# A change to a kernel

A Trainium2 kernel in raw Bass. Each change is traced through the code before it is run; then its result is given, and at the end why.

## The inputs

From the reference program:

~~~python
kernel_name = 'mk_gnn_preln_d1_gnn_r32_729cb2'
~~~

The reference program's inputs, by name, type and shape:

~~~text
x: float32 [3125, 160]
src: int32 [50000]
dst: int32 [50000]
edge_attr_4: float32 [50000, 4]
node_vec1: float32 [3125, 1]
L0_gnn_wm000: float32 [64, 1, 64]
L0_gnn_wm011: float32 [64, 1, 32]
L0_gnn_wm101: float32 [32, 1, 32]
L0_gnn_wm110: float32 [32, 1, 64]
L0_gnn_lm0: float32 [64, 64]
L0_gnn_lm1: float32 [32, 32]
L0_gnn_wu000: float32 [64, 64, 64]
L0_gnn_wu011: float32 [64, 32, 32]
L0_gnn_wu101: float32 [32, 64, 32]
L0_gnn_wu110: float32 [32, 32, 64]
L0_gnn_lu0: float32 [64, 64]
L0_gnn_lu1: float32 [32, 32]
~~~

## The kernel

This version passes the check below. Parts that the changes do not touch are left out, as marked.

~~~python
from contextlib import ExitStack
import numpy as np
import concourse.bass as bass
from concourse import mybir
def gnn_layer(nc, x, src, dst, edge_attr, wm000, wm011, wm101, wm110, lm0, lm1,
              wu000, wu011, wu101, wu110, lu0, lu1, out):
    f32, i32 = mybir.dt.float32, mybir.dt.int32
    ALU, ACT, AX = mybir.AluOpType, mybir.ActivationFunctionType, mybir.AxisListType
    N, D = x.shape
    E = src.shape[0]
    M0, M1 = lm0.shape[0], lm1.shape[0]
    V = 3 * M1
    P = 128
    NB = 25
    B = N // NB
    assert B * NB == N and B <= P and M0 + V == D
    EC = -(-E // P)
    TAIL = E - (P - 1) * EC
    assert 0 < TAIL <= EC
    SC = 17
    NSC = EC // SC
    assert NSC * SC == EC
    REC = 6
    GT = 2
    GE = GT * P
    NG = (E - NB) // GE + NB
    NSLOT = 8
    NPART = 4
    AHEAD = 3
    NT = NG * GT
    DUMP = P * NT
    NPAD = P * EC - E
    GH, GD, GR, GV = 0, D, 2 * D, 2 * D + 3 * M0
    GW = GV + M1
    HALF = GW // 2
    NCH = -(-GW // P)
    GREST = GW - (NCH - 1) * P
    MAGIC = 12582912.0
    FAN_M = M0 + M1
    FAN0 = M0 * M0 + M1 * M1
    FAN1 = 2 * M0 * M1
    C3 = 1.0 / np.sqrt(3.0)
    C0 = M0 * M0 // P
    C1 = M1 * M1 // P
    NC = C0 + C1
    TQ = 4
    HC = 16
    VA = M0 - 2 * HC
    NTC = NC - HC
    NQ = NTC // TQ
    assert 2 * M0 == P and NQ * TQ == NTC and VA % (2 * TQ) == 0
    h_dram = nc.dram_tensor("h_dram", (N, D), f32, kind="Internal").ap()
    t011_dram = nc.dram_tensor("t011_dram", (NB, B, M1 * M1), f32, kind="Internal").ap()
    h0t_dram = nc.dram_tensor("h0t_dram", (NB, M0, B), f32, kind="Internal").ap()
    rec_dram = nc.dram_tensor("rec_dram", (P * NT + NPAD, REC), f32, kind="Internal").ap()
    ctx = ExitStack()
    with ctx:
        def sb(name, shape, dt=f32):
            return ctx.enter_context(nc.sbuf_tensor(name, shape, dt))
        def sem(name):
            return ctx.enter_context(nc.semaphore(name))
        hx_sb = sb("hx_sb", [B, NB, D])
        G = sb("G", [P, NB, 2, HALF])
        ident = sb("ident", [P, P])
        Wm = sb("Wm", [P, NCH, D])
        W0 = sb("W0", [P, NC, M0])
        W101 = sb("W101", [M0, M1, M1])
        gblk_i = sb("gblk_i", [P, NG], i32)
        s = {n: sem(n) for n in (
            "nodes_loaded", "edges_loaded", "attrs_loaded", "zero_sent", "weights_loaded", "edge_memset",
            "consts_made", "weights_zeroed", "weights_scaled", "v", "counts_ready", "prefix_ready",
            "blocks_ready", "local_begun", "rows_ready", "h_ready", "h_stored", "var_ready", "std_ready", "scatters_begun", "staged0", "staged1",
            "scattered0", "scattered1", "G_zeroed")}
        hp = {n: sem(n) for n in (
            "h_staged", "h_transposed", "h_copied", "T011_ready", "T011_staged", "T011_stored",
            "linear_ready", "linear_added", "h0T_stored")}
        n_weights, loads, n_scaled = [], [], []
        EARLY = SC
        NEXT = 4 * SC
        HB = (NB + 1) // 2
        assert (NB + 1) * (NEXT - EARLY) <= HB * EC
        ZB = -(-NT * REC // GW)
        early = ExitStack()
        def eb(name, shape, dt=f32):
            return early.enter_context(nc.sbuf_tensor(name, shape, dt))
        h_sb = eb("h_sb", [B, NB, D])
        src_i = eb("src_i", [P, EC], i32)
        dst_i = eb("dst_i", [P, EC], i32)
        ea = eb("ea", [P, EC, 4])
        src_f = eb("src_f", [P, EC])
# ... lines 91 to 110 left out
        big = early.enter_context(nc.sbuf_tensor("one_hot_blocks", [P, NB + 1, EC], f32))
        scan = early.enter_context(nc.sbuf_tensor("running_places", [P, HB, EC], f32))
        tst = scan[0:B, :, :].rearrange("p b t -> p (b t)")[:, 0:M1 * M1]
        cps_bank = early.enter_context(nc.psum_tensor("count_prefix", [P, 512], f32))
        cps = cps_bank[:, 0:2 * (NB + 1)].rearrange("p (i b) -> p i b", i=2)
        psH = early.enter_context(nc.psum_tensor("psH", [P, 512], f32))
        psL = early.enter_context(nc.psum_tensor("psL", [P, 512], f32))
        psT0 = early.enter_context(nc.psum_tensor("psT0", [P, 2, 512], f32))
        with early, nc.Block() as block:
            @block.sync
            def _(sp):
# ... lines 122 to 138 left out
                def rows(r0, n, c0, w):
                    done = 0
                    while done < n:
                        c, p = divmod(r0 + done, P)
                        m = min(n - done, P - p)
                        sp.dma_start(Wm[p:p + m, c, c0:c0 + w.shape[1]], w[done:done + m, :]).then_inc(wl, 16)
                        done += m
                        loads.append(1)
# ... lines 147 to 167 left out
                sp.dma_start(h_dram.rearrange("(b p) f -> p b f", p=B), h_sb[:, :, :]).then_inc(s["h_stored"], 16)
                sp.sem_inc(hp["h0T_stored"], 16)
                sp.sem_inc(hp["T011_stored"], 16)
                with sp.Fori(0, NB) as b:
                    sp.wait_ge(hp["h_copied"], 2 * b + 2)
# ... lines 173 to 181 left out
            def _(pool):
                pool.memset(src_i[96:P, TAIL:EC], N).then_inc(s["edge_memset"], 1)
                pool.memset(dst_i[96:P, TAIL:EC], 0).then_inc(s["edge_memset"], 1)
                pool.memset(ea[96:P, TAIL:EC, :], 0.0).then_inc(s["edge_memset"], 1)
                pool.wait_ge(s["edge_memset"], 3)
                pool.memset(G[:, 0:ZB, :, :], 0.0).then_inc(s["consts_made"], 1)
                pool.memset(ones[:, :], 1.0).then_inc(s["consts_made"], 1)
                pool.memset(lower[:, :], 0.0).then_inc(s["consts_made"], 1)
                pool.memset(ident[:, :], 0.0).then_inc(s["consts_made"], 1)
                pool.wait_ge(s["consts_made"], 4)
                pool.affine_select(out=lower[:, :], in_=lower[:, :], compare_op=ALU.is_ge, fill=1.0,
                                   base=0, pattern=[[-1, P]], channel_multiplier=1).then_inc(s["consts_made"], 1)
                pool.affine_select(out=ident[:, :], in_=ident[:, :], compare_op=ALU.not_equal, fill=1.0,
                                   base=0, pattern=[[-1, P]], channel_multiplier=1).then_inc(s["consts_made"], 1)
                pool.iota(gidx[:, :], pattern=[[1, NG]], base=0, channel_multiplier=0,
                          allow_small_or_imprecise_dtypes=True).then_inc(s["consts_made"], 1)
                pool.wait_ge(s["consts_made"], 7)
                pool.memset(Wm[:, :, :], 0.0).then_inc(s["weights_zeroed"], 1)
                pool.memset(L1[:, :], 0.0).then_inc(s["weights_zeroed"], 1)
                pool.memset(G[:, ZB:NB, :, :], 0.0).then_inc(s["G_zeroed"], 1)
                pool.wait_ge(s["zero_sent"], 16)
                def step(t, slot):
                    pool.wait_ge(s[f"staged{slot}"], 4 * (t // 2 + 1))
                    for j in range(SC):
                        pool.indirect_dma_start(rec_dram, bass.IndirectOffsetOnAxis(ap=stage_row[:, slot, j:j + 1], axis=0),
                                                stage[:, slot, j, :], None).then_inc(s[f"scattered{slot}"], 16)
                with pool.Fori(0, NSC // 2) as i:
                    for slot in range(2):
                        pool.wait_ge(s[f"staged{slot}"], 4 * i + 4)
                        pool.sem_inc(s["scatters_begun"], 1)
                        for j in range(SC):
                            pool.indirect_dma_start(
                                rec_dram, bass.IndirectOffsetOnAxis(ap=stage_row[:, slot, j:j + 1], axis=0),
                                stage[:, slot, j, :], None).then_inc(s[f"scattered{slot}"], 16)
                for t in range(NSC // 2 * 2, NSC):
                    step(t, t % 2)
                pool.wait_ge(s["scattered0"], 16 * SC * ((NSC + 1) // 2))
                pool.wait_ge(s["scattered1"], 16 * SC * (NSC // 2))
            @block.scalar
            def _(act):
                act.wait_ge(s["blocks_ready"], 1)
                act.activation(local[:, :], blk[:, :], ACT.Copy, scale=-float(B), bias=1.0).then_inc(s["local_begun"], 1)
                act.wait_ge(s["attrs_loaded"], 32)
                act.wait_ge(s["edges_loaded"], 64)
                act.wait_ge(s["rows_ready"], 1)
                def step(c0, slot, value):
                    act.wait_ge(s[f"scattered{slot}"], value) if value is not None else None
                    cols = bass.ds(c0, SC)
                    act.activation(stage_row[:, slot, :], row_f[:, cols], ACT.Copy).then_inc(s[f"staged{slot}"], 1)
                    act.activation(stage[:, slot, :, 0], local[:, cols], ACT.Copy).then_inc(s[f"staged{slot}"], 1)
                    act.activation(stage[:, slot, :, 1].bitcast(i32), dst_i[:, cols], ACT.Copy
                                   ).then_inc(s[f"staged{slot}"], 1)
                    act.activation(stage[:, slot, :, 2:6], ea[:, cols, :], ACT.Copy).then_inc(s[f"staged{slot}"], 1)
                step(0, 0, None)
                act.wait_ge(s["rows_ready"], 2)
                step(SC, 1, None)
                step(2 * SC, 0, 16 * SC)
                step(3 * SC, 1, 16 * SC)
                act.wait_ge(s["var_ready"], 1)
                act.activation(mv[:, 3, :], mv[:, 1, :], ACT.Sqrt).then_inc(s["std_ready"], 1)
                act.wait_ge(s["weights_loaded"], 16 * n_weights[0])
                ws = s["weights_scaled"]
                n_scaled.append(0)
                def scaled(ap, c):
                    n_scaled[0] += 1
                    act.activation(ap, ap, ACT.Copy, scale=float(c)).then_inc(ws, 1)
                def scaled_rows(r0, n, c0, w, c):
                    done = 0
                    while done < n:
                        q, p = divmod(r0 + done, P)
                        m = min(n - done, P - p, P if p == 0 else 2 * M1 if p == 2 * M1 else M1)
                        scaled(Wm[p:p + m, q, c0:c0 + w], c)
                        done += m
                scaled_rows(GH, M0, 0, M0, 1 / np.sqrt(M0))
                scaled_rows(GD, M0, 0, M0, 1 / np.sqrt(FAN_M))
                scaled_rows(GV, M1, 0, M0, C3 / np.sqrt(FAN_M))
                for k in range(3):
                    scaled_rows(GH + M0 + k * M1, M1, M0 + k * M1, M1, 1 / np.sqrt(M1))
                    scaled_rows(GD + M0 + k * M1, M1, M0 + k * M1, M1, 1 / np.sqrt(FAN_M))
                    scaled_rows(GR + k * M0, M0, M0 + k * M1, M1, 1 / np.sqrt(FAN_M))
                scaled(W0[:, 0:C0, :], 1 / np.sqrt(FAN0))
                scaled(W0[:, C0:NC, :], C3 / np.sqrt(FAN0))
                scaled(W011[:, :, :], 1 / np.sqrt(FAN1))
                scaled(W101[:, :, :], 1 / np.sqrt(FAN1))
                scaled(L0[:, :], 1 / np.sqrt(M0))
                scaled(L1[:, :], 1 / np.sqrt(M1))
                act.wait_ge(s["rows_ready"], 3)
                with act.Fori(2, NSC // 2) as i:
                    for slot in range(2):
                        step(i * (2 * SC) + slot * SC, slot, i * (16 * SC))
                for t in range(NSC // 2 * 2, NSC):
                    step(t * SC, t % 2, 16 * SC * (t // 2))
            @block.tensor
            def _(pe):
                pe.wait_ge(s["consts_made"], 7)
                pe.wait_ge(s["counts_ready"], 1)
                pe.matmul(cps[:, 0, :], lower[:, :], cnt[:, :], start=True, stop=True)
                pe.matmul(cps[:, 1, :], ones[:, :], cnt[:, :], start=True, stop=True).then_inc(s["prefix_ready"], 1)
                pe.wait_ge(s["weights_scaled"], n_scaled[0])
                idn = ident[0:B, 0:B]
                with pe.Fori(0, NB) as b:
                    pe.wait_ge(hp["h_staged"], b + 1)
                    pe.transpose(psH[0:V, B:2 * B], hst[:, M0:D], idn)
                    pe.transpose(psH[0:M0, 0:B], hst[:, 0:M0], idn).then_inc(hp["h_transposed"], 1)
                    pe.wait_ge(hp["h_copied"], 2 * b + 2)
                    pe.wait_ge(hp["T011_staged"], b + 1)
                    for i in range(2):
                        last = pe.matmul(psT0[0:B, i, :], h0T[:, :],
                                         W011[:, i * 16:(i + 1) * 16, :].rearrange("p v w -> p (v w)"),
                                         start=True, stop=True)
                    last.then_inc(hp["T011_ready"], 1)
                    pe.wait_ge(hp["linear_added"], 2 * b + 2)
                    pe.matmul(psL[0:B, M0:D], h1T[:, :], L1[:, :], start=True, stop=True)
                    pe.matmul(psL[0:B, 0:M0], h0T[:, :], L0[:, :], start=True, stop=True
                              ).then_inc(hp["linear_ready"], 1)
            @block.vector
            def _(dve):
                n = [0]
                def link(ins):
                    n[0] += 1
                    ins.then_inc(s["v"], 1)
                    dve.wait_ge(s["v"], n[0])
                dve.wait_ge(s["edges_loaded"], 64)
                link(dve.tensor_copy(src_f[:, :], src_i[:, :]))
                link(dve.tensor_scalar(t1[:, :], src_f[:, :], 1.0 / B, 0.5 / B - 0.5, ALU.mult, ALU.add))
                link(dve.tensor_scalar(t2[:, :], t1[:, :], MAGIC, None, ALU.add))
                link(dve.tensor_scalar(blk[:, :], t2[:, :], -MAGIC, None, ALU.add))
                dve.sem_inc(s["blocks_ready"], 1)
                for b in range(NB + 1):
                    ins = dve.tensor_scalar(big[:, b, :], blk[:, :], float(b), 0.0, ALU.is_equal, ALU.add,
# ... lines 312 to 314 left out
                dve.wait_ge(s["v"], n[0])
                dve.sem_inc(s["counts_ready"], 1)
                dve.wait_ge(s["local_begun"], 1)
                link(dve.tensor_tensor(local[:, :], src_f[:, :], local[:, :], ALU.add))
                dve.wait_ge(s["prefix_ready"], 1)
                ceil0, ceil1, ngr, incl, first, base = (small[:, i, :] for i in range(6))
                link(dve.tensor_scalar(ceil0, cps[:, 1, :], 1.0 / GE, 0.5 - 0.5 / GE, ALU.mult, ALU.add))
                link(dve.tensor_scalar(ceil1, ceil0, MAGIC, None, ALU.add))
                link(dve.tensor_scalar(ngr, ceil1, -MAGIC, None, ALU.add))
# ... lines 324 to 326 left out
                link(dve.memset(first[:, NB:NB + 1], float(NG)))
                link(dve.scalar_tensor_tensor(base, first, float(GE), cps[:, 0, :], ALU.mult, ALU.add))
                def rank_columns(c0, c1, held):
                    w, cs = c1 - c0, slice(c0, c1)
                    places = scan[:, :, :].rearrange("p b t -> p (b t)")[:, 0:held * w].rearrange(
                        "p (b t) -> p b t", b=held)
                    for b0 in range(0, NB + 1, held):
                        for b in range(b0, b0 + held):
                            start = base if c0 == 0 else carry
                            ins = dve.tensor_tensor_scan(places[:, b - b0, :], big[:, b, cs], big[:, b, cs],
                                                         start[:, b:b + 1], ALU.add, ALU.bypass)
# ... lines 338 to 340 left out
                        if c1 < EC:
                            link(dve.tensor_copy(carry[:, b0:b0 + held], places[:, :, w - 1]))
                        link(dve.tensor_tensor(big[:, b0:b0 + held, cs], big[:, b0:b0 + held, cs], places, ALU.mult))
                    link(dve.tensor_reduce(t2[:, cs], big[:, :, cs].rearrange("p b t -> p t b"), AX.X, ALU.add))
                    link(dve.tensor_scalar(src_f[:, cs], t2[:, cs], -1.0, None, ALU.add))
                    link(dve.tensor_scalar(t1[:, cs], src_f[:, cs], 1.0 / P, 0.5 / P - 0.5, ALU.mult, ALU.add))
                    link(dve.tensor_scalar(t2[:, cs], t1[:, cs], MAGIC, None, ALU.add))
                    link(dve.tensor_scalar(t1[:, cs], t2[:, cs], -MAGIC, None, ALU.add))
                    link(dve.scalar_tensor_tensor(t2[:, cs], t1[:, cs], -float(P), src_f[:, cs],
                                                  ALU.mult, ALU.add))
                    link(dve.scalar_tensor_tensor(row_f[:, cs], t2[:, cs], float(NT), t1[:, cs], ALU.mult, ALU.add))
                    link(dve.tensor_scalar(t1[:, cs], blk[:, cs], float(NB), None, ALU.is_equal))
                    link(dve.tensor_scalar(t2[:, cs], src_f[:, cs], float(DUMP - NG * GE), None, ALU.add))
                    link(dve.tensor_tensor(t2[:, cs], t2[:, cs], row_f[:, cs], ALU.subtract))
                    link(dve.tensor_tensor(t2[:, cs], t2[:, cs], t1[:, cs], ALU.mult))
                    link(dve.tensor_tensor(row_f[:, cs], row_f[:, cs], t2[:, cs], ALU.add))
                    dve.sem_inc(s["rows_ready"], 1)
                rank_columns(0, EARLY, NB + 1)
                rank_columns(EARLY, NEXT, NB + 1)
# ... lines 360 to 364 left out
                def each(a):
                    return a.unsqueeze(2).broadcast_to([B, NB, D])
                link(dve.tensor_reduce(mv[:, 0, :], xv, AX.X, ALU.add))
                link(dve.tensor_scalar(mv[:, 0, :], mv[:, 0, :], 1.0 / D, None, ALU.mult))
                link(dve.tensor_tensor(xc, xv, each(mv[:, 0, :]), ALU.subtract))
                link(dve.tensor_tensor(sq, xc, xc, ALU.mult))
                link(dve.tensor_reduce(mv[:, 1, :], sq, AX.X, ALU.add))
                link(dve.tensor_scalar(mv[:, 1, :], mv[:, 1, :], 1.0 / D, 1e-5, ALU.mult, ALU.add))
                dve.sem_inc(s["var_ready"], 1)
                dve.wait_ge(s["std_ready"], 1)
                link(dve.reciprocal(mv[:, 2, :], mv[:, 3, :]))
                link(dve.tensor_tensor(sq, xc, each(mv[:, 2, :]), ALU.mult))
                link(dve.tensor_scalar(xc, sq, 0.0, None, ALU.max))
                dve.tensor_copy(h_sb[:, :, 0:M0], xc[:, :, 0:M0]).then_inc(s["h_ready"], 1)
# ... lines 379 to 381 left out
                gview = big[:, :, :].rearrange("p b t -> p (b t)")[:, 0:NB * NG].rearrange("p (b g) -> p g b", b=NB)
                link(dve.tensor_tensor(gview, gidx[:, :].unsqueeze(2).broadcast_to([P, NG, NB]),
                                       incl[:, None, 0:NB].broadcast_to([P, NG, NB]), ALU.is_ge))
                link(dve.tensor_reduce(gidx[:, :], gview, AX.X, ALU.add))
                link(dve.tensor_scalar(gblk_i[:, :], gidx[:, :], float(NB - 1), None, ALU.min))
                dve.sem_inc(hp["T011_staged"], 1)
                dve.sem_inc(hp["linear_added"], 2)
                dve.wait_ge(s["h_ready"], 2)
                with dve.Fori(0, NB) as b:
# ... lines 391 to 406 left out
        rec = sums.enter_context(nc.sbuf_tensor("rec", [P, NSLOT, GT, REC], f32))
        Z = sums.enter_context(nc.sbuf_tensor("Z", [P, NSLOT, GT, GW], f32))
        O = sums.enter_context(nc.sbuf_tensor("O", [P, NSLOT, GT, B], f32))
        rv = sums.enter_context(nc.sbuf_tensor("rv", [P, 2, GT, 3, M1], f32))
        nodes = sums.enter_context(nc.sbuf_tensor("node_numbers", [P, B], f32))
        gp = sums.enter_context(nc.psum_tensor("G_part", [P, NPART, 2, 512], f32))
# ... lines 413 to 417 left out
        LOOPS, LEFT = divmod(NG, NSLOT)
        assert LEFT >= AHEAD and NSLOT % NPART == 0
        rec_rows = rec_dram[0:P * NT, :].rearrange("(p t) c -> p t c", p=P)
        def groups(eng, body):
            with eng.Fori(0, LOOPS) as i:
                for slot in range(NSLOT):
                    body(i * NSLOT + slot, i, slot)
            for slot in range(LEFT):
                body(LOOPS * NSLOT + slot, LOOPS, slot)
        with sums, nc.Block() as block:
            @block.sync
            def _(sp):
                def load(g, turn, slot):
                    sp.wait_ge(q["G_part_ready"], g + 1)
                    sp.dma_start(rec[:, slot, :, :], rec_rows[:, bass.ds(g * GT, GT), :]).then_inc(rec_in[slot], 16)
                groups(sp, load)
            @block.gpsimd
            def _(pool):
                pool.iota(nodes[:, :], pattern=[[1, B]], base=1, channel_multiplier=0,
                          allow_small_or_imprecise_dtypes=True).then_inc(q["numbers_made"], 1)
                def gather(g, turn, slot):
                    pool.wait_ge(q["G_part_ready"], g + 1)
                    pool.wait_ge(rec_in[slot], turn * 16 + 16)
                    pool.sem_inc(q["gathers_begun"], 1)
                    for j in range(GT):
                        pool.indirect_dma_start(
                            Z[:, slot, j, 0:D], None, h_dram,
                            bass.IndirectOffsetOnAxis(ap=rec[:, slot, j, 1:2].bitcast(i32), axis=0)
                        ).then_inc(gathered[slot], 16)
                groups(pool, gather)
            @block.scalar
            def _(act):
                def scale_rows(g, turn, slot):
                    act.wait_ge(gathered[slot], turn * (16 * GT) + 16 * GT)
                    for j in range(GT):
                        act.activation(Z[:, slot, j, GD:GD + D], Z[:, slot, j, GH:GH + D], ACT.Copy,
                                       scale=rec[:, slot, j, 5:6]).then_inc(q["edge_products"], 1)
                        for k in range(1, 3):
                            lo = GR + k * M0
                            act.activation(Z[:, slot, j, lo:lo + M0], Z[:, slot, j, GH:GH + M0], ACT.Copy,
                                           scale=rec[:, slot, j, 2 + k:3 + k]).then_inc(q["edge_products"], 1)
                groups(act, scale_rows)
            @block.tensor
            def _(pe):
                pe.sem_inc(q["G_part_ready"], NSLOT)
                def product(g, turn, slot):
                    pe.wait_ge(q["products"], 3 * g + 3)
                    pe.wait_ge(q["edge_products"], 3 * GT * g + 3 * GT)
                    pe.wait_ge(q["G_added"], g + 1)
                    for j in range(GT):
                        for i in range(2):
                            last = pe.matmul(gp[0:B, slot % NPART, i, 0:HALF], O[:, slot, j, :],
                                             Z[:, slot, j, i * HALF:(i + 1) * HALF], start=j == 0, stop=j == GT - 1)
                    last.then_inc(q["G_part_ready"], 1)
                groups(pe, product)
            @block.vector
            def _(dve):
                dve.sem_inc(q["G_added"], NPART)
                dve.wait_ge(q["numbers_made"], 1)
                def add(g, slot, at):
                    dve.wait_ge(q["G_part_ready"], g + 1 + NSLOT)
                    dve.wait_ge(q["G_added"], g + NPART)
                    dve.tensor_tensor(G[0:B, bass.ds(at, 1), :, :], G[0:B, bass.ds(at, 1), :, :],
                                      gp[0:B, slot % NPART:slot % NPART + 1, :, 0:HALF], ALU.add).then_inc(q["G_added"], 1)
                def products(g, turn, slot):
                    c = rec[:, slot, :, :]
                    zs = Z[:, slot, :, :]
                    h = slot % 2
                    dve.wait_ge(rec_in[slot], turn * 16 + 16)
                    dve.wait_ge(q["G_part_ready"], g + 1)
                    dve.tensor_tensor(O[:, slot, :, :], nodes[:, None, :].broadcast_to([P, GT, B]),
                                      c[:, :, 0:1].broadcast_to([P, GT, B]), ALU.is_equal).then_inc(q["products"], 1)
                    dve.wait_ge(gathered[slot], turn * (16 * GT) + 16 * GT)
                    dve.tensor_tensor(rv[:, h, :, :, :], zs[:, :, M0:D].rearrange("p j (k u) -> p j k u", k=3),
                                      c[:, :, 2:5].unsqueeze(3).broadcast_to([P, GT, 3, M1]), ALU.mult
                                      ).then_inc(q["rv_step"], 1)
                    dve.tensor_tensor(zs[:, :, GR:GR + M0], zs[:, :, 0:M0], c[:, :, 2:3].broadcast_to([P, GT, M0]),
                                      ALU.mult).then_inc(q["products"], 1)
                    dve.wait_ge(q["rv_step"], g + 1)
                    dve.tensor_reduce(zs[:, :, GV:GW], rv[:, h, :, :, :].rearrange("p j k u -> p j u k"), AX.X, ALU.add
                                      ).then_inc(q["products"], 1)
                def block_numbers(g0, n):
                    return nc.values_load_multi_w_load_instructions(
                        gblk_i[0:1, bass.ds(g0, n)], engines=[mybir.EngineType.DVE], min_val=0, max_val=NB - 1)[1]
                for g in range(AHEAD):
                    products(g, 0, g)
                with dve.Fori(0, LOOPS) as i:
                    at = block_numbers(i * NSLOT, NSLOT)
                    for slot in range(NSLOT):
                        g = i * NSLOT + slot
                        products(g + AHEAD, i + (slot + AHEAD) // NSLOT, (slot + AHEAD) % NSLOT)
                        add(g, slot, at[slot])
                at = block_numbers(LOOPS * NSLOT, LEFT)
                for slot in range(LEFT):
                    if slot + AHEAD < LEFT:
                        products(LOOPS * NSLOT + slot + AHEAD, LOOPS, slot + AHEAD)
                    add(LOOPS * NSLOT + slot, slot, at[slot])
        up = ExitStack()
        def ub(name, shape):
            return up.enter_context(nc.sbuf_tensor(name, shape, f32))
        Gs = ub("Gs", [B, 2, GW])
        hs = ub("hs", [B, 2, D])
        GT_ = ub("GT", [P, 2, NCH, B])
        a_sb = ub("agg", [B, 2, D])
        a00 = ub("a00", [B, 2, 2, M0])
        a0T = ub("a0T", [P, 2, B])
        hb = ub("hb", [P, HC, B])
        pairsT = ub("pairsT", [P, 2, HC, B])
        t011 = ub("t011", [B, 2, M1, M1])
        pairs = ub("pairs", [B, 2, NTC * P])
        q3 = ub("q3", [B, 3, M1 * M1])
        PT = ub("PT", [P, 2, TQ, B])
        sumT = ub("sumT", [P, 2, B])
        fold = ub("fold", [P, M0])
        prod = ub("prod", [B, 3, 2, M1, M1])
        vsum = ub("vsum", [B, 2, 3, M1])
        res = ub("res", [B, 2, D])
        psA = up.enter_context(nc.psum_tensor("psA", [P, 2, 512], f32))
        psO = up.enter_context(nc.psum_tensor("psO", [P, 2, 512], f32))
        psT = up.enter_context(nc.psum_tensor("psT", [P, 2, 512], f32))
        psP = up.enter_context(nc.psum_tensor("psP", [P, 2, 512], f32))
        u = {n: sem(n) for n in (
            "block_staged", "preparing", "prepared", "T101_ready", "T101_used", "products_by_vector",
            "products_by_pool", "vsum_ready", "pairs_by_vector", "pairs_by_pool", "pairs_by_scalar", "pool_step",
            "chunks_transposed", "chunks_copied", "chunks_summed", "res_ready", "res_stored",
            "hb_in", "loads_begun", "fold_made", "sums_copied", "out0_ready")}
        NPREP = 5
        out_v = out.rearrange("(b p) f -> p b f", p=B)
        PREP_AT = (0, 1, 2)
        T_AT = 3
        VP = 16
        stored = [sem("stored0"), sem("stored1")]
        t011_in = [sem("t011_in0"), sem("t011_in1")]
        hs_in = [sem("hs_in0"), sem("hs_in1")]
        def pipelined(eng, step):
            loops = (NB - 2) // 2
            with eng.Fori(0, loops) as i:
                for slot in range(2):
                    step(i * 2 + slot, slot, i * 2 + slot + 1)
            for b in range(2 * loops, NB):
                step(b, b % 2, b + 1 if b + 1 < NB else None)
        def from_second(eng, step):
            step(0, 0)
            loops = (NB - 2) // 2
            with eng.Fori(0, loops) as i:
                for n in range(2):
                    step(i * 2 + n + 1, 1 - n)
            for b in range(2 * loops + 1, NB):
                step(b, b % 2)
        def pairs_free(b):
            return 1 if isinstance(b, int) and b == 0 else b * NQ - NQ + 2
        def vectors(a, slot):
            return a[:, slot, M0:D].rearrange("p (k u) -> p k u", k=3)
        with up, nc.Block() as block:
            @block.scalar
            def _(act):
                act.sem_inc(u["chunks_copied"], 2)
                act.sem_inc(u["prepared"], 1)
                def stage(b, slot):
                    act.activation(Gs[:, slot, :], G[0:B, bass.ds(b, 1), :, :].rearrange("p b i f -> p (b i f)"),
                                   ACT.Copy).then_inc(u["block_staged"], 1)
                def prepare(b, slot, part):
                    act.wait_ge(u["preparing"], 3 * b + 1 + part)
                    def copy(dst, of):
                        act.activation(dst, of, ACT.Copy).then_inc(u["prepared"], 1)
                    if part == 0:
                        copy(GT_[:, slot, 0:4, :], psA[:, 0, 0:4 * B].rearrange("p (c n) -> p c n", c=4))
                        copy(GT_[0:GREST, slot, 4, :], psA[0:GREST, 1, 0:B])
                    elif part == 1:
                        copy(a_sb[:, slot, :], psA[0:B, 0, 0:D])
                        copy(a00[:, slot, :, :], psA[0:B, 0, None, 0:M0].broadcast_to([B, 2, M0]))
                    else:
                        copy(a0T[:, slot, :], psA[:, 1, 0:B])
                def pair(b, slot, r):
                    row = 2 * HC + r
                    act.activation(pairs[:, slot, r * M0:(r + 1) * M0], a_sb[:, slot, 0:M0], ACT.Copy,
                                   scale=hs[:, slot, row:row + 1]).then_inc(u["pairs_by_scalar"], 1)
                def all_pairs(b, slot, rows):
                    act.wait_ge(u["prepared"], NPREP * b + 4)
                    act.wait_ge(hs_in[slot], (b - slot) * 8 + 16)
                    for r in rows:
                        pair(b, slot, r)
                def step(b, slot, nxt):
                    for c in range(NQ):
                        act.wait_ge(u["chunks_transposed"], b * NQ + c + 1)
                        act.wait_ge(u["chunks_summed"], b * NQ + c + 1)
                        act.activation(PT[:, c % 2, :, :], psP[:, c % 2, 0:TQ * B].rearrange("p (c n) -> p c n", c=TQ),
                                       ACT.Copy).then_inc(u["chunks_copied"], 1)
                        if nxt is not None:
                            if c in PREP_AT:
                                prepare(nxt, 1 - slot, PREP_AT.index(c))
                            if c > 0:
                                all_pairs(nxt, 1 - slot, range(VA * (c - 1) // (NQ - 1), VA * c // (NQ - 1)))
                    if not isinstance(b, int) or b + 2 < NB:
                        stage(b + 2, slot)
                    act.wait_ge(u["chunks_summed"], b * NQ + NQ + 2)
                    act.activation(sumT[:, slot, :], psO[:, slot, 0:B], ACT.Copy).then_inc(u["sums_copied"], 1)
                for i in range(2):
                    half = slice(i * M0, (i + 1) * M0)
                    act.activation(fold[half, :], ident[half, half], ACT.Copy).then_inc(u["fold_made"], 1)
                stage(0, 0)
                for part in range(3):
                    prepare(0, 0, part)
                all_pairs(0, 0, range(VA))
                stage(1, 1)
                pipelined(act, step)
            @block.tensor
            def _(pe):
                pe.sem_inc(u["chunks_summed"], 2)
                idn = ident[0:B, 0:B]
                def prepare(b, slot, part):
                    if part == 0:
                        pe.wait_ge(u["block_staged"], b + 1)
                        pe.wait_ge(u["prepared"], NPREP * b + 1)
                        for c in range(4):
                            pe.transpose(psA[:, 0, c * B:(c + 1) * B], Gs[:, slot, c * P:(c + 1) * P], idn)
                        last = pe.transpose(psA[0:GREST, 1, 0:B], Gs[:, slot, 4 * P:GW], idn)
                    elif part == 1:
                        pe.wait_ge(u["prepared"], NPREP * b + 3)
                        for c in range(NCH):
                            k = P if c < NCH - 1 else GREST
                            last = pe.matmul(psA[0:B, 0, 0:D], GT_[0:k, slot, c, :], Wm[0:k, c, :],
                                             start=c == 0, stop=c == NCH - 1)
                    else:
                        pe.wait_ge(u["prepared"], NPREP * b + 5)
                        last = pe.transpose(psA[:, 1, 0:B], a00[:, slot, :, :].rearrange("p i v -> p (i v)"), idn)
                    last.then_inc(u["preparing"], 1)
                def first_products(b, slot):
                    pe.wait_ge(u["T101_used"], b + 1)
                    pe.wait_ge(u["prepared"], NPREP * b + 6)
                    for i in range(2):
                        last = pe.matmul(psT[0:B, i, :], a0T[0:M0, slot, :],
                                         W101[:, i * 16:(i + 1) * 16, :].rearrange("p u w -> p (u w)"),
                                         start=True, stop=True)
                    last.then_inc(u["T101_ready"], 1)
                def fold_sums(b, slot):
                    pe.wait_ge(u["sums_copied"], b + 1)
                    pe.matmul(psO[0:B, slot, P:P + M0], sumT[:, slot, :], fold[:, :], start=True, stop=True
                              ).then_inc(u["out0_ready"], 1)
                def step(b, slot):
                    nxt = b + 1 if not isinstance(b, int) or b + 1 < NB else None
                    pe.wait_ge(u["pairs_by_vector"], b + 1)
                    pe.wait_ge(u["res_ready"], 2 * b + 1)
                    chunks = iter(range(NC))
                    def sum_chunk(pairs_T, ch):
                        turn = next(chunks)
                        half = slice(turn % 2 * M0, (turn % 2 + 1) * M0)
                        return pe.matmul(psO[half, slot, 0:B], W0[:, ch, :], pairs_T,
                                         start=turn < 2, stop=turn >= NC - 2)
                    for c in range(NQ + 1):
                        if c < NQ:
                            pe.wait_ge(u["chunks_copied"], b * NQ + c + 1)
                            if 2 * TQ * c < VA:
                                pe.wait_ge(u["pairs_by_scalar"], VA * b + 2 * TQ * (c + 1))
                            else:
                                pe.wait_ge(u["pairs_by_pool"], b + 2)
                            for m in range(TQ):
                                ch = c * TQ + m
                                last = pe.transpose(psP[:, c % 2, m * B:(m + 1) * B],
                                                    pairs[:, slot, ch * P:(ch + 1) * P], idn)
                            last.then_inc(u["chunks_transposed"], 1)
                        if nxt is not None and c in PREP_AT:
                            prepare(nxt, 1 - slot, PREP_AT.index(c))
                        if nxt is not None and c == T_AT:
                            first_products(nxt, 1 - slot)
                        for ch in range(HC * c // (NQ + 1), HC * (c + 1) // (NQ + 1)):
                            sum_chunk(pairsT[:, slot, ch, :], ch)
                        if c == 1 and (not isinstance(b, int) or b > 0):
                            fold_sums(b - 1, 1 - slot)
                        if c > 0:
                            pe.wait_ge(u["chunks_copied"], b * NQ + c + 2)
                            for m in range(TQ):
                                last = sum_chunk(PT[:, (c - 1) % 2, m, :], HC + (c - 1) * TQ + m)
                            last.then_inc(u["chunks_summed"], 1)
                for part in range(3):
                    prepare(0, 0, part)
                first_products(0, 0)
                pe.wait_ge(u["fold_made"], 2)
                from_second(pe, step)
                fold_sums(NB - 1, (NB - 1) % 2)
            @block.gpsimd
            def _(pool):
                pool.sem_inc(u["pairs_by_pool"], 1)
                def make_pairs(b, slot):
                    pool.wait_ge(u["prepared"], NPREP * b + 4)
                    pool.wait_ge(hs_in[slot], (b - slot) * 8 + 16)
                    pool.wait_ge(u["chunks_summed"], pairs_free(b))
                    pool.wait_ge(u["pairs_by_pool"], b + 1)
                    a, h = a_sb[:, slot, :], hs[:, slot, :]
                    for k in range(3):
                        lo = M0 + k * M1
                        pool.tensor_tensor(q3[:, k, :].rearrange("p (u v) -> p u v", v=M1),
                                           h[:, lo:lo + M1].unsqueeze(2).broadcast_to([B, M1, M1]),
                                           a[:, None, lo:lo + M1].broadcast_to([B, M1, M1]), ALU.mult
                                           ).then_inc(u["pool_step"], 1)
                    pool.wait_ge(u["pool_step"], 4 * b + 3)
                    pool.tensor_tensor(q3[:, 0, :], q3[:, 0, :], q3[:, 1, :], ALU.add).then_inc(u["pool_step"], 1)
                    pool.wait_ge(u["pool_step"], 4 * b + 4)
                    pool.tensor_tensor(pairs[:, slot, VA * M0:NTC * P], q3[:, 0, :], q3[:, 2, :], ALU.add
                                       ).then_inc(u["pairs_by_pool"], 1)
                def products(b, slot):
                    pool.wait_ge(t011_in[slot], (b - slot) * 8 + 16)
                    pool.wait_ge(u["vsum_ready"], b + 1)
                    pool.tensor_tensor(prod[:, :, 0, 0:VP, :], t011[:, slot, None, 0:VP, :].broadcast_to([B, 3, VP, M1]),
                                       vectors(a_sb, slot)[:, :, 0:VP].unsqueeze(3).broadcast_to([B, 3, VP, M1]),
                                       ALU.mult).then_inc(u["products_by_pool"], 1)
                def step(b, slot, nxt):
                    products(b, slot)
                    if nxt is not None:
                        make_pairs(nxt, 1 - slot)
                make_pairs(0, 0)
                pipelined(pool, step)
            @block.vector
            def _(dve):
                dve.sem_inc(u["T101_used"], 1)
                dve.sem_inc(u["res_ready"], 4)
                dve.sem_inc(u["vsum_ready"], 1)
                def make_pairs(b, slot):
                    dve.wait_ge(u["prepared"], NPREP * b + 6)
                    dve.wait_ge(u["hb_in"], b * 32 + 32)
                    dve.wait_ge(u["chunks_summed"], pairs_free(b))
                    dve.tensor_tensor(pairsT[:, slot, :, :], hb[:, :, :], a0T[:, slot, None, :].broadcast_to([P, HC, B]),
                                      ALU.mult).then_inc(u["pairs_by_vector"], 1)
                def second_products(b, slot):
                    dve.wait_ge(u["T101_ready"], b + 1)
                    dve.wait_ge(hs_in[slot], (b - slot) * 8 + 16)
                    dve.wait_ge(u["vsum_ready"], b + 1)
                    dve.tensor_tensor(
                        prod[:, :, 1, :, :],
                        psT[0:B, :, :].rearrange("p i (c w) -> p (i c) w", w=M1)[:, None, :, :].broadcast_to([B, 3, M1, M1]),
                        vectors(hs, slot).unsqueeze(3).broadcast_to([B, 3, M1, M1]), ALU.mult
                    ).then_inc(u["T101_used"], 1)
                    dve.wait_ge(t011_in[slot], (b - slot) * 8 + 16)
                    n = M1 - VP
                    dve.tensor_tensor(prod[:, :, 0, VP:M1, :], t011[:, slot, None, VP:M1, :].broadcast_to([B, 3, n, M1]),
                                      vectors(a_sb, slot)[:, :, VP:M1].unsqueeze(3).broadcast_to([B, 3, n, M1]),
                                      ALU.mult).then_inc(u["products_by_vector"], 1)
                def vector_sums(b, slot):
                    dve.wait_ge(u["T101_used"], b + 2)
                    dve.wait_ge(u["products_by_vector"], b + 1)
                    dve.wait_ge(u["products_by_pool"], b + 1)
                    dve.tensor_reduce(vsum[:, slot, :, :], prod[:, :, :, :, :].rearrange("p k i c w -> p k w (i c)"),
                                      AX.X, ALU.add).then_inc(u["vsum_ready"], 1)
                def finish(b, slot):
                    at = bass.ds(b, 1)
                    dve.wait_ge(u["out0_ready"], b + 1)
                    dve.wait_ge(u["res_stored"], b + 1)
                    dve.wait_ge(u["vsum_ready"], b + 2)
                    dve.tensor_tensor(res[:, slot, None, 0:M0], psO[0:B, slot, None, P:P + M0], hx_sb[:, at, 0:M0], ALU.add
                                      ).then_inc(u["res_ready"], 1)
                    dve.tensor_tensor(res[:, slot, None, M0:D].rearrange("p b (u k) -> p b u k", k=3),
                                      vsum[:, slot, :, :].rearrange("p k u -> p u k")[:, None, :, :],
                                      hx_sb[:, at, M0:D].rearrange("p b (u k) -> p b u k", k=3), ALU.add
                                      ).then_inc(u["res_ready"], 1)
                def step(b, slot):
                    second_products(b, slot)
                    vector_sums(b, slot)
                    if not isinstance(b, int) or b > 0:
                        finish(b - 1, 1 - slot)
                    if not isinstance(b, int) or b + 1 < NB:
                        make_pairs(b + 1, 1 - slot)
                make_pairs(0, 0)
                from_second(dve, step)
                finish(NB - 1, (NB - 1) % 2)
            @block.sync
            def _(sp):
                sp.sem_inc(u["res_stored"], 2)
                def load_hb(b):
                    for i in range(2):
                        rows = h0t_dram[bass.ds(b, 1), i * HC:(i + 1) * HC, :].rearrange("b u n -> b (u n)")
                        sp.dma_start(hb[i * M0:(i + 1) * M0, :, :].rearrange("p u n -> p (u n)")[:, None, :],
                                     rows[None, :, :].broadcast_to([M0, 1, HC * B])).then_inc(u["hb_in"], 16)
                def load(b, slot):
                    sp.dma_start(hs[:, slot, None, :], h_dram.rearrange("(b p) f -> p b f", p=B)[:, bass.ds(b, 1), :]
                                 ).then_inc(hs_in[slot], 16)
                    sp.dma_start(t011[:, slot, :, :].rearrange("p v w -> p (v w)")[:, None, :],
                                 t011_dram[bass.ds(b, 1), :, :].rearrange("b p f -> p b f")
                                 ).then_inc(t011_in[slot], 16)
                def step(b, slot, nxt):
                    if not isinstance(b, int) or b + 2 < NB:
                        sp.wait_ge(u["pairs_by_vector"], b + 2)
                        sp.sem_inc(u["loads_begun"], 1)
                        load_hb(b + 2)
                        sp.wait_ge(u["pairs_by_scalar"], b * VA + VA)
                        sp.sem_inc(u["loads_begun"], 1)
                        sp.wait_ge(u["pairs_by_pool"], b + 2)
                        sp.sem_inc(u["loads_begun"], 1)
                        sp.wait_ge(u["T101_used"], b + 2)
                        sp.sem_inc(u["loads_begun"], 1)
                        sp.wait_ge(u["products_by_pool"], b + 1)
                        sp.wait_ge(u["products_by_vector"], b + 1)
                        sp.sem_inc(u["loads_begun"], 1)
                        load(b + 2, slot)
                    sp.wait_ge(u["res_ready"], 2 * b + 6)
                    sp.dma_start(out_v[:, bass.ds(b, 1), :], res[:, slot, None, :]).then_inc(stored[slot], 16)
                    sp.wait_ge(stored[slot], (b - slot) * 8 + 16)
                    sp.sem_inc(u["res_stored"], 1)
                load(0, 0)
                load_hb(0)
                load(1, 1)
                sp.wait_ge(u["pairs_by_vector"], 1)
                load_hb(1)
                pipelined(sp, step)
                sp.wait_ge(stored[0], 16 * ((NB + 1) // 2))
                sp.wait_ge(stored[1], 16 * (NB // 2))
_INS = ["x", "src", "dst", "edge_attr_4"] + ["L0_gnn_" + n for n in (
    "wm000", "wm011", "wm101", "wm110", "lm0", "lm1", "wu000", "wu011", "wu101", "wu110", "lu0", "lu1")]
def kernel(**inputs):
    import concourse.bacc as _bacc
    from concourse.bass_utils import run_bass_kernel_spmd as _run
    nc = _bacc.Bacc("TRN2", target_bir_lowering=False, num_devices=1)
    arrays, args = {}, []
    for name in _INS:
        a = np.ascontiguousarray(inputs[name])
        arrays[f"in_{name}"] = a
        args.append(nc.dram_tensor(f"in_{name}", a.shape, mybir.dt.from_np(a.dtype), kind="ExternalInput").ap())
    shape = arrays["in_x"].shape
    args.append(nc.dram_tensor("out", shape, mybir.dt.float32, kind="ExternalOutput").ap())
    gnn_layer(nc, *args)
    r = _run(nc, [arrays], core_ids=[0])
    return r.results[0]["out"]
~~~

## The check

Each version is built for the chip and then run in the instruction-level simulator with its race detector on. The run must end, and the outputs must be finite and agree with the reference within bounds. A version can fail by a data race, a semaphore race, a deadlock, NaN or inf, wrong values, a read of memory that it has not written, or a refusal by the build. The simulator fills memory that was never written with NaN and refuses most reads of bytes that still belong to an earlier tile.

## Change 1, to the kernel above

~~~diff
--- before.py
+++ after.py
@@ -46,9 +46,10 @@
     TQ = 4
     HC = 16
     VA = M0 - 2 * HC
+    VF = 16
     NTC = NC - HC
     NQ = NTC // TQ
-    assert 2 * M0 == P and NQ * TQ == NTC and VA % (2 * TQ) == 0
+    assert 2 * M0 == P and NQ * TQ == NTC and VA % (2 * TQ) == 0 and VF % (2 * TQ) == 0
     h_dram = nc.dram_tensor("h_dram", (N, D), f32, kind="Internal").ap()
     t011_dram = nc.dram_tensor("t011_dram", (NB, B, M1 * M1), f32, kind="Internal").ap()
     h0t_dram = nc.dram_tensor("h0t_dram", (NB, M0, B), f32, kind="Internal").ap()
@@ -538,9 +539,10 @@
         psP = up.enter_context(nc.psum_tensor("psP", [P, 2, 512], f32))
         u = {n: sem(n) for n in (
             "block_staged", "preparing", "prepared", "T101_ready", "T101_used", "products_by_vector",
-            "products_by_pool", "vsum_ready", "pairs_by_vector", "pairs_by_pool", "pairs_by_scalar", "pool_step",
+            "products_by_pool", "vsum_ready", "pairs_by_vector", "pairs_by_pool", "rows_paired", "pool_step",
             "chunks_transposed", "chunks_copied", "chunks_summed", "res_ready", "res_stored",
-            "hb_in", "loads_begun", "fold_made", "sums_copied", "out0_ready")}
+            "hb_in", "loads_begun", "fold_made", "sums_copied", "out0_ready",
+            "first_rows_paired")}
         NPREP = 5
         out_v = out.rearrange("(b p) f -> p b f", p=B)
         PREP_AT = (0, 1, 2)
@@ -573,6 +575,7 @@
             def _(act):
                 act.sem_inc(u["chunks_copied"], 2)
                 act.sem_inc(u["prepared"], 1)
+                act.sem_inc(u["rows_paired"], VF)
                 def stage(b, slot):
                     act.activation(Gs[:, slot, :], G[0:B, bass.ds(b, 1), :, :].rearrange("p b i f -> p (b i f)"),
                                    ACT.Copy).then_inc(u["block_staged"], 1)
@@ -591,7 +594,7 @@
                 def pair(b, slot, r):
                     row = 2 * HC + r
                     act.activation(pairs[:, slot, r * M0:(r + 1) * M0], a_sb[:, slot, 0:M0], ACT.Copy,
-                                   scale=hs[:, slot, row:row + 1]).then_inc(u["pairs_by_scalar"], 1)
+                                   scale=hs[:, slot, row:row + 1]).then_inc(u["rows_paired"], 1)
                 def all_pairs(b, slot, rows):
                     act.wait_ge(u["prepared"], NPREP * b + 4)
                     act.wait_ge(hs_in[slot], (b - slot) * 8 + 16)
@@ -618,7 +621,7 @@
                 stage(0, 0)
                 for part in range(3):
                     prepare(0, 0, part)
-                all_pairs(0, 0, range(VA))
+                all_pairs(0, 0, range(VA - VF))
                 stage(1, 1)
                 pipelined(act, step)
             @block.tensor
@@ -667,8 +670,13 @@
                     for c in range(NQ + 1):
                         if c < NQ:
                             pe.wait_ge(u["chunks_copied"], b * NQ + c + 1)
-                            if 2 * TQ * c < VA:
-                                pe.wait_ge(u["pairs_by_scalar"], VA * b + 2 * TQ * (c + 1))
+                            if isinstance(b, int) and b == 0 and 2 * TQ * c < VA:
+                                if 2 * TQ * c < VA - VF:
+                                    pe.wait_ge(u["rows_paired"], VF + 2 * TQ * (c + 1))
+                                else:
+                                    pe.wait_ge(u["first_rows_paired"], 1)
+                            elif 2 * TQ * c < VA:
+                                pe.wait_ge(u["rows_paired"], VA * b + 2 * TQ * (c + 1))
                             else:
                                 pe.wait_ge(u["pairs_by_pool"], b + 2)
                             for m in range(TQ):
@@ -771,12 +779,19 @@
                                       ).then_inc(u["res_ready"], 1)
                 def step(b, slot):
                     second_products(b, slot)
+                    if isinstance(b, int) and b == NB - 1:
+                        finish(b - 1, 1 - slot)
+                        vector_sums(b, slot)
+                        return
                     vector_sums(b, slot)
                     if not isinstance(b, int) or b > 0:
                         finish(b - 1, 1 - slot)
-                    if not isinstance(b, int) or b + 1 < NB:
-                        make_pairs(b + 1, 1 - slot)
+                    make_pairs(b + 1, 1 - slot)
                 make_pairs(0, 0)
+                dve.wait_ge(hs_in[0], 16)
+                dve.tensor_tensor(pairs[:, 0, (VA - VF) * M0:VA * M0].rearrange("p (u v) -> p u v", v=M0),
+                                  hs[:, 0, M0 - VF:M0].unsqueeze(2).broadcast_to([B, VF, M0]),
+                                  a_sb[:, 0, None, 0:M0].broadcast_to([B, VF, M0]), ALU.mult).then_inc(u["first_rows_paired"], 1)
                 from_second(dve, step)
                 finish(NB - 1, (NB - 1) % 2)
             @block.sync
@@ -798,7 +813,7 @@
                         sp.wait_ge(u["pairs_by_vector"], b + 2)
                         sp.sem_inc(u["loads_begun"], 1)
                         load_hb(b + 2)
-                        sp.wait_ge(u["pairs_by_scalar"], b * VA + VA)
+                        sp.wait_ge(u["rows_paired"], b * VA + VA)
                         sp.sem_inc(u["loads_begun"], 1)
                         sp.wait_ge(u["pairs_by_pool"], b + 2)
                         sp.sem_inc(u["loads_begun"], 1)
~~~

### Trace

1. The hunks, in order.
- Constants: adds `VF = 16` and an assertion on it.
- Semaphores: `pairs_by_scalar` becomes `rows_paired`, and `first_rows_paired` is new.
- Scalar start: `act.sem_inc(u["rows_paired"], VF)`.
- `pair`: increments the renamed semaphore.
- Scalar prologue: `all_pairs(0, 0, range(VA - VF))`, so fewer rows of `pairs[:, 0]`.
- Tensor `step`: a separate wait choice for b = 0.
- Vector `step`: for b = NB-1, `finish(b - 1)` comes before `vector_sums(b)`, then a return. `make_pairs(b + 1)` becomes unconditional.
- Vector prologue: a new `tensor_tensor` into `pairs[:, 0, ...]` from `hs[:, 0]` and `a_sb[:, 0]`.
- Sync `step`: the renamed wait.

2. Constants. `2 * M0 == P` gives M0 = 64. The two matmuls over `i * 16:(i + 1) * 16` give M1 = 32, so D = 160. C0 = 32, C1 = 8, NC = 40, HC = 16, VA = 32, NTC = 24, NQ = 6. `VF % (2 * TQ)` is 16 % 8 = 0, so the assertion holds. No use of `pairs_by_scalar` is left in the printed lines: the pair, the tensor wait and the sync wait are all renamed.

3. Are the rows split without a gap? ACT writes r = 0..15, columns 0..1023, with scale column `2 * HC + r` = 32..47. The vector op writes columns (32-16)*64 = 1024 to 2048, from `hs[:, 0, M0 - VF:M0]` = columns 48..63. Row r = 16 + u therefore uses h column 48 + u, which is 32 + r, as `pair` would. Layout "(u v)" with v = 64 puts a_sb column v innermost, also matching. Pool writes from VA*M0 = 2048 up to 3072. The values are fp32 products of the same two factors, and the regions are disjoint.

4. Shapes and legality. Output [B, 16, 64]; `hs[...]` unsqueezed and broadcast to [B, 16, 64]; `a_sb[:, 0, None, 0:M0]` broadcast to [B, 16, 64]. All are SBUF fp32 tensors starting at partition 0. The Trainium skill, on VectorE, warns of two SBUF inputs in different start quadrants; here both start in quadrant 0. Two SBUF inputs can block GpSimd reads, which costs only time. No buffer is added.

5. Are the inputs written before the read? `make_pairs(0, 0)` made the same engine wait for `prepared >= 6`: 1 initial, 2 from part 0, 2 from part 1, 1 from part 2. That includes the `a_sb` copy. `hs[:, 0]` comes from `load(0, 0)`, and `dve.wait_ge(hs_in[0], 16)` asks for its full 16. A second increment of `hs_in[0]` comes from load(2), which sits behind `T101_used >= 2`, an increment issued by this engine after the wait. No other increment can satisfy the wait.

6. Tensor waits at b = 0. c = 0: 0 < 16, waits `rows_paired >= 16 + 8 = 24`, that is 8 ACT rows. The chunks are 0..3, columns 0..511, rows 0..7, covered. c = 1: 8 < 16, waits 32, rows 8..15. c = 2: 16 < 16 is false, waits `first_rows_paired >= 1`, columns 1024..1535. c = 3 is the same, up to 2047. c = 4: 32 < 32 is false, takes the pool wait, columns 2048 on. `step(0, 0)` is called with a Python int outside the loop, so the branch is chosen for b = 0 only.

7. Later trips. After b = 0 the count is 16 + 16 = 32 = VA. b = 1 adds rows through `range(VA * (c - 1) // 5, VA * c // 5)` for c = 1..5: 0..6, 6..12, 12..19, 19..25, 25..32, a total of 32. The tensor wait at b = 1, c = 0 is 32 + 8 = 40. At b = 24, c = 3 it is 768 + 32 = 800, the final total. The initial `sem_inc` and all `pair` increments come from ACT's one stream, with the `sem_inc` first, so no mixture of producers can meet 24 early.

8. Overwriting `pairs[:, 0]` and `a_sb[:, 0]`. Their b = 2 versions are written by ACT in its step 1. ACT step 0 waited for `chunks_transposed >= 6`, and PE step 0 passed `first_rows_paired >= 1` before c = 2. Both the vector op's write and its `a_sb` read are therefore complete. Pool's slot-0 `make_pairs(2)` touches other columns of `pairs`.

9. Overwriting `hs[:, 0]`. Sync's `load(2, 0)` waits for `pairs_by_vector >= 2`, `rows_paired >= 32`, `pairs_by_pool >= 2`, `T101_used >= 2`, `products_by_pool >= 1`, `products_by_vector >= 1`. Can the DMA land while the new op still reads `hs`? `rows_paired >= 32` no longer stands for rows 16..31 and nothing in sync waits for `first_rows_paired`. `make_pairs(1)` waits for `chunks_summed >= 2`, already met at start, so PE's wait does not help. What remains is the vector stream. `T101_used` reaches 2 at completion of `second_products(0)`'s first op, `products_by_vector` 1 at the second, `vector_sums(0)` follows, and `make_pairs(1)` gives `pairs_by_vector` 2. All are issued after the new op.
The Trainium skill's PSUM page calls the VectorE queue strict FIFO, and its VectorE page says the next op, when held, does not start until the pipe has emptied. The same page warns that this makes no same-engine read-after-write safe, because a write may become visible late. Here the earlier access is a read, whose inputs must be consumed before later ops have run to completion. Three later vector ops with completion increments stand between that read and the load. The order holds, though it rests on in-order completion instead of the op's own semaphore.

10. Neighbours of the new op. `make_pairs(0, 0)` writes `pairsT` and reads `hb` and `a0T`; the new op touches none of them. `second_products(0)` reads `hs`, `a_sb`, `psT` and `t011` and writes `prod`, so no byte written by the new op is read on the vector engine. The new op waits only for loads and `prepared`, so it cannot form a cycle.

11. The reordered last step. `from_second` runs b = 0, then 1..22 in 11 trips, then ints 23 and 24. At 24, `finish(23, 1)` waits for `out0_ready >= 24`, `res_stored >= 24` and `vsum_ready >= 25`. `vsum_ready` is 1 + 24 after `vector_sums(23)`: met. `out0_ready` 24 comes from `fold_sums(23)` in PE step 24 after c = 1, needing `pairs_by_vector >= 25` (made at vector step 23) and `res_ready >= 49`, which is 4 + 2*22 + 1 from `finish(22)`: met. `res_stored` 24 needs sync steps 0..21, which depend on `finish(21)` at most. Neither PE nor pool needs `vector_sums(24)` first: pool `products(24)` wants `vsum_ready >= 25`. No cycle.

12. Data in that swap. `finish(23)` reads `vsum[:, 1]`, `vector_sums(24)` writes `vsum[:, 0]`. The final `finish(24)` waits for `vsum_ready >= 26`, given by `vector_sums(24)`. `vector_sums(24)` keeps its three waits on products. Sync's `res_ready >= 2 * 23 + 6 = 52` equals 4 + 48 after `finish(23)`, so the right block is stored.

13. Unconditional `make_pairs(b + 1)`: b = 24 has returned, b = 23 makes 24 and b = 0 makes 1, the same set as before. The left-out lines (partly left out: `rank_columns`) belong to earlier blocks that the diff does not touch.

14. Weighing. Counts, values, shapes and the last-step order close. The riskiest new access is the vector read of `hs[:, 0, 48:64]` against sync's `load(2, 0)`. It is closed by `sp.wait_ge(u["T101_used"], b + 2)` together with the vector engine's in-order execution. A detector that wants the op's own semaphore would report a race there. The forecast is a pass.

Verdict before the run: it passes the check (chance of passing: 82 in 100).

### Result

The version passed the check.

## Why change 1 passed

A near version failed with a semaphore race:

~~~text
SemaphoreRace: PE (I-2120) waits for semaphore $167 rows_paired >= 8, which can be met by Activation (I-1681) (incremented it to 1), Activation (I-1682) (incremented it to 2), Activation (I-1683) (incremented it to 3), Activation (I-1684) (incremented it to 4), Activation (I-1685) (incremented it to 5), Activation (I-1686) (incremented it to 6), Activation (I-1687) (incremented it to 7), Activation (I-1688) (incremented it to 8) and also by Activation (I-1697) (incremented it to 32): on hardware the wait may pass after either.
~~~

From that version to this one:

~~~diff
--- before.py
+++ after.py
@@ -47,7 +47,8 @@
     HC = 16
     VA = M0 - 2 * HC
+    VF = 16
     NTC = NC - HC
     NQ = NTC // TQ
-    assert 2 * M0 == P and NQ * TQ == NTC and VA % (2 * TQ) == 0
+    assert 2 * M0 == P and NQ * TQ == NTC and VA % (2 * TQ) == 0 and VF % (2 * TQ) == 0
     h_dram = nc.dram_tensor("h_dram", (N, D), f32, kind="Internal").ap()
     t011_dram = nc.dram_tensor("t011_dram", (NB, B, M1 * M1), f32, kind="Internal").ap()
@@ -547,5 +548,4 @@
         PREP_AT = (0, 1, 2)
         T_AT = 3
-        VF = 16
         VP = 16
         stored = [sem("stored0"), sem("stored1")]
@@ -576,4 +576,5 @@
                 act.sem_inc(u["chunks_copied"], 2)
                 act.sem_inc(u["prepared"], 1)
+                act.sem_inc(u["rows_paired"], VF)
                 def stage(b, slot):
                     act.activation(Gs[:, slot, :], G[0:B, bass.ds(b, 1), :, :].rearrange("p b i f -> p (b i f)"),
@@ -622,5 +623,4 @@
                     prepare(0, 0, part)
                 all_pairs(0, 0, range(VA - VF))
-                act.sem_inc(u["rows_paired"], VF)
                 stage(1, 1)
                 pipelined(act, step)
@@ -671,6 +671,9 @@
                         if c < NQ:
                             pe.wait_ge(u["chunks_copied"], b * NQ + c + 1)
-                            if isinstance(b, int) and b == 0 and VA - VF < 2 * TQ * (c + 1) <= VA:
-                                pe.wait_ge(u["first_rows_paired"], 1)
+                            if isinstance(b, int) and b == 0 and 2 * TQ * c < VA:
+                                if 2 * TQ * c < VA - VF:
+                                    pe.wait_ge(u["rows_paired"], VF + 2 * TQ * (c + 1))
+                                else:
+                                    pe.wait_ge(u["first_rows_paired"], 1)
                             elif 2 * TQ * c < VA:
                                 pe.wait_ge(u["rows_paired"], VA * b + 2 * TQ * (c + 1))
~~~

The place that could most easily have broken is block 0's row count. `act.sem_inc(u["rows_paired"], VF)` adds 16 for rows that ACT does not make.

In the near version it followed `all_pairs(0, 0, range(VA - VF))`, and PE's first wait was `rows_paired >= 8`. The message names two ways to meet it: activations I-1681 to I-1688, or I-1697, which took the count to 32. I-1697 is that late `sem_inc`: block 0's 16 activations bring the count to 16, and it adds VF = 16 to make 32. The Trainium skill's PSUM page says the sequencer waits only for earlier instructions to be dispatched, so such an increment is no completion signal. PE could then transpose unfinished rows.

Here the increment precedes the pairs and `pe.wait_ge(u["rows_paired"], VF + 2 * TQ * (c + 1))` asks for 24, then 32. The 16 alone cannot meet 24, and neither can block 0's 16 activations alone. Eight rows must finish for 24 and all sixteen for 32. ACT's rows for block 1 cannot fill in, because they sit behind `chunks_transposed >= 2`, which PE gives only after its wait for 32. The vector rows have their own semaphore, `first_rows_paired`.

The deciding rule comes from the message and that page; the thresholds come from the code.

The trace in hindsight. The forecast was right. Steps 6 and 7 decided it. Step 7's reason, "one stream, with the `sem_inc` first", leaves out the sums: 16 alone or 16 activations alone stay below 24, and 32 needs both.

Step 9 is false in "Three later vector ops": four with completion increments follow, giving `T101_used`, `products_by_vector`, `vsum_ready` and `pairs_by_vector`. Step 10 is false in "waits only for loads and `prepared`": `make_pairs(0, 0)` also waits for `chunks_summed >= 1`, already met by PE's `sem_inc` of 2.

Step 9 is also false in "so PE's wait does not help" and in "instead of the op's own semaphore", and step 14 repeats this. `make_pairs(1)` waits for `prepared >= 11`, whose last increment follows PE's part 2 of `prepare(1, ...)` at c = 2, after `pe.wait_ge(u["first_rows_paired"], 1)`. Sync's wait for `pairs_by_vector >= 2` thus puts `load(2, 0)` behind the new op's own semaphore, so a detector that wants it has no race to report there. On a chip this was not run. No step's verdict rested on left-out lines.

To carry over. When a bare `sem_inc` stands in for work moved off an engine, check each wait on that semaphore: unless the increments that it counts include the required completions and those that it does not count are ordered after the wait or after those that it counts, its threshold should be out of reach of the completions alone and of the bare increment with fewer than the required completions, so that the required completions are always included.
